# A change to a kernel

A Trainium2 kernel in raw Bass. Each change is traced through the code before it is run; then its result is given, and at the end why.

## The inputs

The reference program's inputs, by name, type and shape:

~~~text
L0_attn_inputs: float32 [8, 512, 128]
L0_attn_wq0: float32 [128, 128]
L0_attn_wq1: float32 [128, 128]
L0_attn_wk0: float32 [128, 128]
L0_attn_wk1: float32 [128, 128]
L0_attn_wv: float32 [128, 128]
L0_attn_wo: float32 [128, 128]
L0_attn_l0: float32 [8]
L0_attn_l1: float32 [8]
L0_attn_l2: float32 [8]
L0_attn_l3: float32 [8]
L0_attn_ln_w: float32 [16, 8]
L0_attn_ln_b: float32 [16, 8]
L0_ffn_gate_w: float32 [128, 4]
L0_ffn_gate_b: float32 [4]
L0_ffn_sw1: float32 [2, 128, 512]
L0_ffn_sb1: float32 [2, 512]
L0_ffn_sw2: float32 [2, 512, 128]
L0_ffn_sb2: float32 [2, 128]
L0_ffn_rw1: float32 [4, 128, 512]
L0_ffn_rb1: float32 [4, 512]
L0_ffn_rw2: float32 [4, 512, 128]
L0_ffn_rb2: float32 [4, 128]
L1_attn_Wq: float32 [128, 128]
L1_attn_bq: float32 [128]
L1_attn_Wk: float32 [128, 128]
L1_attn_bk: float32 [128]
L1_attn_Wv: float32 [128, 128]
L1_attn_bv: float32 [128]
L1_attn_Wo: float32 [128, 128]
L1_attn_bo: float32 [128]
L1_ffn_router_w: float32 [64, 128]
L1_ffn_correction_bias: float32 [64]
L1_ffn_up_w: float32 [64, 128, 64]
L1_ffn_down_w: float32 [64, 64, 128]
L1_ffn_shared_up_w: float32 [128, 256]
L1_ffn_shared_down_w: float32 [256, 128]
L2_attn_ln_w: float32 [128]
L2_attn_ln_b: float32 [128]
L2_attn_Wq: float32 [128, 128]
L2_attn_Wk: float32 [128, 128]
L2_attn_Wv: float32 [128, 256]
L2_attn_conv_q: float32 [128, 4]
L2_attn_conv_k: float32 [128, 4]
L2_attn_conv_v: float32 [256, 4]
L2_attn_Wb: float32 [128, 4]
L2_attn_Wa: float32 [128, 4]
L2_attn_A_log: float32 [4]
L2_attn_dt_bias: float32 [4]
L2_attn_Wg: float32 [128, 256]
L2_attn_norm_w: float32 [64]
L2_attn_Wo: float32 [256, 128]
L2_ffn_gate_w: float32 [128, 8]
L2_ffn_gate_b: float32 [8]
L2_ffn_w1: float32 [8, 128, 512]
L2_ffn_b1: float32 [8, 512]
L2_ffn_w2: float32 [8, 512, 128]
L2_ffn_b2: float32 [8, 128]
L3_attn_Wq: float32 [128, 1024]
L3_attn_Wk: float32 [128, 1024]
L3_attn_Wv: float32 [128, 1024]
L3_attn_Wo: float32 [1024, 128]
L3_attn_bo: float32 [128]
L3_attn_rel_pos_bias: float32 [16, 128]
L3_ffn_w_gate: int32 [384, 128]
L3_ffn_w_up: int32 [384, 128]
L3_ffn_w_down: int32 [128, 384]
~~~

## The kernel

This version passes the check below. Parts that the changes do not touch are left out, as marked.

~~~python
from contextlib import ExitStack, contextmanager
import numpy as np
import concourse.bass as bass
from concourse import mybir
P = 128
D = 128
B, T = 8, 512
NT = B * T // P
QT = T // P
EPS = 1e-5
ALU = mybir.AluOpType
ACT = mybir.ActivationFunctionType
AX = mybir.AxisListType
F32 = mybir.dt.float32
BF16 = mybir.dt.bfloat16
I32 = mybir.dt.int32
class Phase:
    def __init__(self, nc, ctx, name, tail):
        self.nc, self.ctx, self.name, self.sems, self.tail = nc, ctx, name, [], tail
    def sb(self, name, shape, dt=F32):
        return self.ctx.enter_context(self.nc.sbuf_tensor(f"{self.name}_{name}", shape, dt))
    def ps(self, name, shape, dt=F32):
        return self.ctx.enter_context(self.nc.psum_tensor(f"{self.name}_{name}", shape, dt))
    def sem(self, name):
        s = self.ctx.enter_context(self.nc.semaphore(f"{self.name}_{name}"))
        self.sems.append(s)
        return s
@contextmanager
def phase(nc, name):
    with ExitStack() as ctx:
        p = Phase(nc, ctx, name, None)
        yield p
        nums = [s.num for s in p.sems]
        if nums:
            with nc.Block() as block:
                @block.gpsimd
                def _(pool):
                    pool.sem_clear(range(min(nums), max(nums) + 1))
def scaled(eng, n, per, plus=0):
    if isinstance(n, int):
        return n * per + plus
    return eng.snap(n * per + plus)
class Chain:
    def __init__(self, eng, sem, per):
        self.eng, self.sem, self.per, self.k = eng, sem, per, 0
    def step(self, n):
        self.base, self.k = scaled(self.eng, n, self.per), 0
    def did(self, ins):
        self.k += 1
        return ins.then_inc(self.sem, 1)
    def wait(self):
        self.eng.wait_ge(self.sem, self.base + self.k)
    def link(self, ins):
        self.did(ins)
        self.wait()
    def over(self):
        assert self.k == self.per, (self.k, self.per)
def norm_phase(nc, R, name, combine, second=None, store=None):
    with phase(nc, name) as p:
        NV = 2 if second else 1
        per = (QT + 1) * NV + (2 if combine else 0)
        ex = p.sb("ex", [P, 2, T])
        xn = p.sb("xn", [P, 2, QT, D])
        xm = p.sb("xm", [P, 2, QT, D])
        stats = p.sb("stats", [P, 2, QT, 6])
# ... lines 66 to 77 left out
        s_xT = p.sem("xT")
        with nc.Block() as block:
            @block.gpsimd
            def _(pool):
                nc.gpsimd.memset(half[:, :], -0.5).then_inc(s_half, 1)
                pool.wait_ge(s_half, 1)
                with pool.Fori(0, B // 2) as i:
                    for u in range(2):
                        n = i * 2 + u
                        for v in range(NV):
                            pool.wait_ge(s_var, scaled(pool, n, NV, v + 1))
                            nc.gpsimd.tensor_tensor(rs[:, u], ve[:, u], half[:, :], ALU.pow).then_inc(s_rs, 1)
            @block.scalar
            def _(act):
                def body(i, first, last):
# ... lines 93 to 99 left out
                    for u in range(2):
                        n = i * 2 + u
                        for v in range(NV):
# ... lines 103 to 105 left out
                            else:
                                nc.scalar.activation(R.xn2T[:, bass.ds(n * T, T)], pT[:, (v + u * NV) % 2], ACT.Identity,
# ... lines 108 to 182 left out
def project_phase(nc, R, name, wqk, bqk, wv, bv, parts, vtok, qscale=None, mean=None):
    M2 = len(wqk)
    with phase(nc, name) as p:
# ... lines 186 to 195 left out
        s_w = p.sem("w")
# ... lines 197 to 219 left out
        with nc.Block() as block:
            @block.sync
            def _(sp):
# ... lines 223 to 231 left out
                with sp.Fori(0, NBODY) as i:
                    at = At(sp, i)
                    for g in range(2 * M2):
                        u, m = divmod(g, M2)
# ... lines 236 to 329 left out
def attend_phase(nc, R, name, maps, parts, ext, gain, vtok, heads, masks=None, lamb=None, negmax=None):
# ... lines 331 to 338 left out
    IT = UN * QT
    DV = DH + 1
    with phase(nc, name) as p:
# ... lines 342 to 382 left out
        with nc.Block() as block:
# ... lines 384 to 438 left out
            def _(pe):
# ... lines 440 to 442 left out
                def pass1(at, h, r, early):
                    u, (x, j) = h % NB, divmod(r, QT)
# ... lines 445 to 458 left out
                def pass2(at, g, s, early):
                    kt, x = divmod(s, UN)
# ... lines 461 to 516 left out
            def _(act):
                def expo(at, g, s, first):
                    kt, x = divmod(s, UN)
# ... lines 520 to 606 left out
def outproj_phase(nc, R, name, heads, wo, bo=None, ln=None, mask=None):
    with phase(nc, name) as p:
# ... lines 609 to 620 left out
        s_w, s_eps, s_var, s_rs = p.sem("w"), p.sem("eps"), p.sem("var"), p.sem("rs")
# ... lines 622 to 630 left out
        with nc.Block() as block:
            @block.sync
            def _(sp):
                sp.dma_start(w[:, :], wo).then_inc(s_w, 16)
                if bo is not None:
                    sp.dma_start(bt[:, :, :], bo).then_inc(s_w, 16)
                if ln is not None:
                    sp.dma_start(lw[:, 0], ln[0]).then_inc(s_w, 16)
                    sp.dma_start(lw[:, 1], ln[1]).then_inc(s_w, 16)
# ... lines 640 to 724 left out
def lambda_phase(nc, t, lam):
    with phase(nc, "lam") as p:
# ... lines 727 to 731 left out
        with nc.Block() as block:
            @block.sync
            def _(sp):
                for k in range(4):
                    sp.dma_start(l[:, k], t[f"l{k}"].partition_broadcast(P)).then_inc(s_in, 16)
            @block.vector
            def _(dve):
                dve.wait_ge(s_in, 64)
                nc.vector.tensor_tensor(pr[:, :, :], l[:, 0::2], l[:, 1::2], ALU.mult)
                dve.drain()
                nc.vector.reduce_sum(dot[:, :], pr[:, :, :], AX.X).then_inc(s_dot, 1)
                dve.wait_ge(s_e, 1)
                nc.vector.tensor_scalar(e[:, :], e[:, :], 0.8, None, ALU.subtract)
                dve.drain()
                nc.vector.tensor_tensor(lam[:, :], e[:, 0:1], e[:, 1:2], ALU.add)
            @block.scalar
            def _(act):
                act.wait_ge(s_dot, 1)
                nc.scalar.activation(e[:, :], dot[:, :], ACT.Exp).then_inc(s_e, 1)
def layer0_attention(nc, R, t):
    with ExitStack() as ctx:
        keep = lambda name, shape: ctx.enter_context(nc.sbuf_tensor(name, shape, F32))
# ... lines 754 to 759 left out
                      qscale=t["qscale0"])
        attend_phase(nc, R, "att0", 2, parts, t["ext0"], t["gain0"], vtok, heads, masks=t["masks"], lamb=lam)
        outproj_phase(nc, R, "out0", heads, t["wo"], ln=(t["ln_w0"], t["ln_b0"]))
def logits_phase(nc, R, name, gw, gb, NE, lg, xT=None):
    xT = R.xnT if xT is None else xT
    with phase(nc, name) as p:
        w = p.sb("w", [P, NE])
        b = p.sb("b", [NE, 1])
        lT = p.sb("lT", [NE, 2, T])
        pl = p.ps("pl", [P, 2, T])
        pt = p.ps("pt", [P, 2, T])
        s_w, s_l, s_lT, s_t, s_lg = p.sem("w"), p.sem("l"), p.sem("lT"), p.sem("t"), p.sem("lg")
        NBODY = B // 2
        with nc.Block() as block:
            @block.sync
            def _(sp):
                sp.dma_start(w[:, :], gw).then_inc(s_w, 16)
                sp.dma_start(b[:, :], gb).then_inc(s_w, 16)
            @block.tensor
            def _(pe):
                pe.wait_ge(s_w, 32)
                def body(i, first, last):
                    at = At(pe, i)
                    for u in range(2):
# ... lines 784 to 789 stand in the diff
                        pe.nop(nofuse=True)
                        for q in range(QT):
                            ins = nc.tensor.transpose(pt[:, u, q * NE:(q + 1) * NE], lT[:, u, q * P:(q + 1) * P], R.ident[:NE, :NE])
                        ins.then_inc(s_t, 1)
                run_bodies(pe, NBODY, body)
            @block.scalar
            def _(act):
                act.wait_ge(s_w, 32)
                def body(i, first, last):
                    at = At(act, i)
                    for u in range(2):
                        act.wait_ge(s_l, at(2, u + 1))
# ... lines 802 to 807 stand in the diff
                run_bodies(act, NBODY, body)
def top2_phase(nc, R, name, lg, NE, lower, wts, normalise, capacity=None, constants=None):
    with phase(nc, name) as p:
        mx = p.sb("mx", [P, NT, 1])
        sm = p.sb("sm", [P, NT, 1])
        pr = p.sb("pr", [P, NT, NE])
        gt = p.sb("gt", [P, NT, NE * NE])
        eq = p.sb("eq", [P, NT, NE * NE])
        lo = p.sb("lo", [P, NE * NE])
        rank = p.sb("rank", [P, NT, NE])
        s_c, s_sub, s_exp, s_sel, s_cnt = p.sem("c"), p.sem("sub"), p.sem("exp"), p.sem("sel"), p.sem("cnt")
        if capacity:
            tri = p.sb("tri", [P, 2, P])
            cnt = p.sb("cnt", [P, NT, NE])
            tot = p.sb("tot", [P, NT, NE])
            run = p.sb("run", [P, NE, NT])
            one = p.sb("one", [P, NT])
            pc = p.ps("pc", [P, 2, T])
        v3 = lambda a: a.rearrange("p t (e f) -> p t e f", e=NE)
        wide = lambda a: a.broadcast_to([P, NT, NE])
        with nc.Block() as block:
            @block.sync
            def _(sp):
                sp.dma_start(lo[:, :], lower).then_inc(s_c, 16)
                if capacity:
                    sp.dma_start(tri[:, 0], constants["upto"]).then_inc(s_c, 16)
                    sp.dma_start(tri[:, 1], constants["ones"]).then_inc(s_c, 16)
            @block.scalar
            def _(act):
                act.wait_ge(s_sub, 1)
                nc.scalar.activation(pr[:, :, :], pr[:, :, :], ACT.Exp).then_inc(s_exp, 1)
            if capacity:
                @block.tensor
                def _(pe):
                    pe.wait_ge(s_c, 48)
                    pe.wait_ge(s_sel, 1)
                    flat = rank[:, :, :].rearrange("p t e -> p (t e)")
                    nc.tensor.matmul(pc[:, 0, :NT * NE], tri[:, 0], flat, start=True, stop=True)
                    nc.tensor.matmul(pc[:, 1, :NT * NE], tri[:, 1], flat, start=True, stop=True).then_inc(s_cnt, 1)
            @block.vector
            def _(dve):
                def then(ins):
                    dve.drain()
                then(nc.vector.reduce_max(mx[:, :, 0], lg[:, :, :], AX.X))
                nc.vector.tensor_tensor(pr[:, :, :], lg[:, :, :], wide(mx[:, :, :]), ALU.subtract).then_inc(s_sub, 1)
# ... lines 853 to 883 left out
                    then(nc.vector.tensor_tensor(w, w, cnt[:, :, :], ALU.mult))
def turn_weights_phase(nc, R, name, wts, NE, wT, b2=None):
    with phase(nc, name) as p:
        st = p.sb("st", [P, 2, QT, NE])
        wt = p.sb("wt", [NE, 2, T])
        b = p.sb("b", [NE, D]) if b2 is not None else None
        pt = p.ps("pt", [P, 2, T])
        pf = p.ps("pf", [P, 2, T])
        s_b, s_st, s_t, s_wt, s_f, s_out = p.sem("b"), p.sem("st"), p.sem("t"), p.sem("wt"), p.sem("f"), p.sem("out")
        NBODY = B // 2
        with nc.Block() as block:
            if b2 is not None:
                @block.sync
                def _(sp):
                    sp.dma_start(b[:, :], b2).then_inc(s_b, 16)
            @block.vector
            def _(dve):
                if b2 is None:
                    nc.vector.memset(R.f[:, :, :], 0.0)
                def body(i, first, last):
                    at = At(dve, i)
                    for u in range(2):
                        n = i * 2 + u
                        if not first:
# ... lines 908 to 913 stand in the diff
                            nc.vector.tensor_copy(R.f[:, bass.ds(n * QT, QT), :].rearrange("p q d -> p (q d)"), pf[:, u]).then_inc(s_out, 1)
                run_bodies(dve, NBODY, body)
            @block.scalar
            def _(act):
                def body(i, first, last):
                    at = At(act, i)
                    for u in range(2):
                        act.wait_ge(s_t, at(2, u + 1))
                        if b2 is not None:
                            if not first:
                                act.wait_ge(s_f, at(2, u - 1))
                            nc.scalar.activation(wt[:, u], pt[:NE, u], ACT.Copy).then_inc(s_wt, 1)
                        else:
                            nc.scalar.activation(wT[:NE, bass.ds((i * 2 + u) * T, T)], pt[:NE, u], ACT.Copy).then_inc(s_wt, 1)
                run_bodies(act, NBODY, body)
            @block.tensor
            def _(pe):
                if b2 is not None:
                    pe.wait_ge(s_b, 16)
                def body(i, first, last):
                    at = At(pe, i)
                    for u in range(2):
                        pe.wait_ge(s_st, at(2, u + 1))
                        if not first:
                            pe.wait_ge(s_wt, at(2, u - 1))
# ... lines 939 to 944 stand in the diff
                                pe.wait_ge(s_out, at(2, u - 1))
                            for q in range(QT):
                                ins = nc.tensor.matmul(pf[:, u, q * P:(q + 1) * P], wt[:, u, q * P:(q + 1) * P], b[:, :], start=True, stop=True)
                            ins.then_inc(s_f, 1)
                run_bodies(pe, NBODY, body)
def experts_phase(nc, R, name, NE, w1, b1, w2, wts, U=4):
    with phase(nc, name) as p:
        a1 = p.sb("a1", [P, 2, U, P])
        a2 = p.sb("a2", [P, 2, U, D])
        bb = p.sb("bb", [P, NE, U])
        bs = p.sb("bs", [P, 2, U])
        h = p.sb("h", [P, 2, T])
        ws = p.sb("ws", [P, 2, QT, 1])
        ph = p.ps("ph", [P, 2, T])
        po = p.ps("po", [P, 2, T])
        s_b = p.sem("b")
        s_w = [p.sem("w0"), p.sem("w1")]
        s_bs = p.sem("bs")
        s_up = p.sem("up")
        s_h = p.sem("h")
        s_o = p.sem("o")
        s_f = p.sem("f")
        NBODY = NE // 2
        IT = 2 * B
        with nc.Block() as block:
            @block.sync
            def _(sp):
                sp.dma_start(bb[:, :, :], b1).then_inc(s_b, 16)
                def body(i, first, last):
                    at = At(sp, i)
                    for v in range(2):
                        e = i * 2 + v
                        if not first:
                            sp.wait_ge(s_o, at(IT, B * (v - 1)))
                        sp.dma_start(a1[:, v].rearrange("p u f -> p (u f)"), w1[bass.ds(e, 1), :, :].rearrange("o p f -> (o p) f")).then_inc(s_w[v], 16)
                        sp.dma_start(a2[:, v].rearrange("p u f -> p (u f)"), w2[bass.ds(e, 1), :, :].rearrange("o p f -> (o p) f")).then_inc(s_w[v], 16)
                run_bodies(sp, NBODY, body)
            @block.gpsimd
            def _(pool):
                pool.wait_ge(s_b, 16)
                def body(i, first, last):
                    at = At(pool, i)
                    for v in range(2):
                        if not first:
                            pool.wait_ge(s_h, at(IT * U, B * U * (v - 1)))
                        nc.gpsimd.tensor_copy(bs[:, v], bb[:, bass.ds(i * 2 + v, 1), :].rearrange("p o u -> p (o u)")).then_inc(s_bs, 1)
                run_bodies(pool, NBODY, body)
            @block.tensor
            def _(pe):
                def body(i, first, last):
                    at = At(pe, i)
                    def up(g, u):
                        v, b = divmod(g, B)
                        k = g * U + u
                        if not (first and k < 2):
                            pe.wait_ge(s_h, at(IT * U, k - 1))
                        nc.tensor.matmul(ph[:, u % 2], a1[:, v, u], R.xnT[:, b * T:(b + 1) * T], start=True, stop=True).then_inc(s_up, 1)
                    def down(g, u):
                        v, b = divmod(g, B)
                        if u == 0 and not (first and g < 2):
                            pe.wait_ge(s_f, at(IT, g - 1))
                        pe.wait_ge(s_h, at(IT * U, g * U + u + 1))
                        for q in range(QT):
                            ins = nc.tensor.matmul(po[:, g % 2, q * P:(q + 1) * P], h[:, u % 2, q * P:(q + 1) * P], a2[:, v, u],
                                                   start=(u == 0 and q == 0), stop=(u == U - 1), skip_group_check=True)
                        if u == U - 1:
                            ins.then_inc(s_o, 1)
                    for g in range(IT):
                        v = g // B
                        if g % B == 0:
                            pe.wait_ge(s_w[v], at(32, 32))
                        up(g, 0)
                        for u in range(U):
                            if u + 1 < U:
                                up(g, u + 1)
                            down(g, u)
                run_bodies(pe, NBODY, body)
            @block.scalar
            def _(act):
                def body(i, first, last):
                    at = At(act, i)
                    for g in range(IT):
                        v = g // B
                        if g % B == 0:
                            act.wait_ge(s_bs, at(2, v + 1))
                        for u in range(U):
                            k = g * U + u
                            act.wait_ge(s_up, at(IT * U, k + 1))
                            nc.scalar.activation(h[:, u % 2], ph[:, u % 2], ACT.Relu, bias=bs[:, v, u:u + 1]).then_inc(s_h, 1)
                run_bodies(act, NBODY, body)
            @block.vector
            def _(dve):
                def body(i, first, last):
                    at = At(dve, i)
                    for g in range(IT):
                        v, b = divmod(g, B)
                        dve.drain()
                        nc.vector.tensor_copy(ws[:, g % 2], wts[:, b * QT:(b + 1) * QT, bass.ds(i * 2 + v, 1)])
                        dve.drain()
                        dve.wait_ge(s_o, at(IT, g + 1))
                        for q in range(QT):
                            ft = R.f[:, b * QT + q]
# ... lines 1047 to 1050 left out
def layer0_gate(nc, R, t):
    with ExitStack() as ctx:
        lg = ctx.enter_context(nc.sbuf_tensor("lg0", [P, NT, 4], F32))
        wts = ctx.enter_context(nc.sbuf_tensor("wts0", [P, NT, 6], F32))
        logits_phase(nc, R, "lg_0", t["gw0"], t["gb0"], 4, lg)
        top2_phase(nc, R, "top0", lg, 4, t["lower4"], wts, False)
        with phase(nc, "half0") as p:
            with nc.Block() as block:
                @block.vector
                def _(dve):
                    nc.vector.memset(wts[:, :, 4:6], 0.5)
        turn_weights_phase(nc, R, "turn0", wts, 6, None, b2=t["b2_0"])
        experts_phase(nc, R, "ex0", 6, t["w1_0"], t["b1_0"], t["w2_0"], wts)
def pick_phase(nc, R, name, negmax, total, count, mask):
    with phase(nc, name) as p:
        N = B * NH
        GONE = -3.0e38
        sp_ = p.sb("sp", [P, QT, N])
# ... lines 1069 to 1073 left out
        s_sp, s_t, s_mk, s_m = p.sem("sp"), p.sem("t"), p.sem("mk"), p.sem("m")
        scale = DH ** -0.5
        with nc.Block() as block:
            @block.vector
            def _(dve):
# ... lines 1079 to 1088 left out
                full, more = divmod(count, 8)
# ... lines 1090 to 1101 left out
            def _(pe):
                pe.wait_ge(s_sp, 1)
                for q in range(QT):
                    ins = nc.tensor.transpose(pT[:, q * P:(q + 1) * P], sp_[:, q], R.ident[:, :])
                ins.then_inc(s_t, 1)
                pe.wait_ge(s_mk, 1)
                for q in range(QT):
                    ins = nc.tensor.transpose(pM[:, q * P:(q + 1) * P], mk[:, q * P:(q + 1) * P], R.ident[:, :])
                ins.then_inc(s_m, 1)
def layer1_attention(nc, R, t):
    with ExitStack() as ctx:
        keep = lambda name, shape: ctx.enter_context(nc.sbuf_tensor(name, shape, F32))
# ... lines 1114 to 1124 left out
def route_phase(nc, R, name, lg, cbias, comb):
    NE, G, M = 64, 8, 8
    CH = 8
    with phase(nc, name) as p:
# ... lines 1129 to 1147 left out
        with nc.Block() as block:
            @block.sync
            def _(sp):
                sp.dma_start(cb[:, :], cbias[0]).then_inc(s_in, 16)
                sp.dma_start(lo[:, :], cbias[1]).then_inc(s_in, 16)
            @block.scalar
            def _(act):
                nc.scalar.activation(sc[:, :, :], lg[:, :, :], ACT.Sigmoid).then_inc(s_sg, 1)
# ... lines 1156 to 1204 left out
def pairs_phase(nc, R, name, NPAIR, w1, w2, sel, cA, cB):
    NC = cB.shape[0]
    with phase(nc, name) as p:
# ... lines 1208 to 1215 left out
        s_w = [p.sem("w0"), p.sem("w1")]
        s_sel = p.sem("sel")
        s_up = p.sem("up")
# ... lines 1219 to 1224 left out
        IT = 2 * B
        with nc.Block() as block:
# ... lines 1227 to 1259 left out
            def _(pe):
                def body(i, first, last):
                    at = At(pe, i)
                    def up(g, first):
                        v, b = (g // B) % 2, g % B
                        if g % B == 0:
                            pe.wait_ge(s_w[v], at(48, 48 * (g // IT + 1)))
                            pe.wait_ge(s_sel, at(2, g // B + 1))
                        if not (first and g < 2):
                            pe.wait_ge(s_c, at(IT, g - 1))
                        nc.tensor.matmul(ph[:, g % 2], a[:, v, 0], R.xnT[:, b * T:(b + 1) * T], start=True, stop=True)
                        nc.tensor.matmul(pc[:, g % 2], sb_[:, v, 0], cA[:, b * T:(b + 1) * T], start=True, stop=False)
                        nc.tensor.matmul(pc[:, g % 2], sb_[:NC, v, 1], cB[:, b * T:(b + 1) * T], start=False, stop=True).then_inc(s_up, 1)
                    def down(g, first):
                        v = g // B
                        pe.wait_ge(s_h, at(IT, g + 1))
                        if not (first and g < 2):
                            pe.wait_ge(s_f, at(IT, g - 1))
                        for q in range(QT):
                            ins = nc.tensor.matmul(po[:, g % 2, q * P:(q + 1) * P], h[:, g % 2, q * P:(q + 1) * P], a[:, v, 1], start=True, stop=True)
                        ins.then_inc(s_o, 1)
                    if first:
                        up(0, True)
                        up(1, True)
                    for g in range(IT):
                        if not (last and g + 2 >= IT):
                            up(g + 2, first)
                        down(g, first)
                run_bodies(pe, NBODY, body)
            @block.scalar
            def _(act):
                def body(i, first, last):
                    at = At(act, i)
                    for g in range(IT):
                        act.wait_ge(s_up, at(IT, g + 1))
                        if not (first and g < 2):
                            act.wait_ge(s_h, at(IT, g - 1))
                        nc.scalar.activation(r[:, g % 2], ph[:, g % 2], ACT.Relu).then_inc(s_r, 1)
                run_bodies(act, NBODY, body)
# ... lines 1299 to 1320 left out
def layer1_gate(nc, R, t):
    with ExitStack() as ctx:
        keep = lambda name, shape: ctx.enter_context(nc.sbuf_tensor(name, shape, F32))
        lg = keep("lg1", [P, NT, 64])
# ... lines 1325 to 1330 left out
        logits_phase(nc, R, "lg_1", t["rw1"], t["rb1"], 64, lg)
        route_phase(nc, R, "route", lg, (t["cbias"], t["lower8"]), comb)
        with phase(nc, "one1") as p:
            with nc.Block() as block:
# ... lines 1335 to 1350 left out
def layer2_gate(nc, R, t):
    with ExitStack() as ctx:
        lg = ctx.enter_context(nc.sbuf_tensor("lg2", [P, NT, 8], F32))
        wts = ctx.enter_context(nc.sbuf_tensor("wts2", [P, NT, 8], F32))
        logits_phase(nc, R, "lg_2", t["gw2"], t["gb2"], 8, lg)
        top2_phase(nc, R, "top2", lg, 8, t["lower8"], wts, True, capacity=int(1.25 * B * T / 8), constants=t)
        turn_weights_phase(nc, R, "turn2", wts, 8, None, b2=t["b2_2"])
        experts_phase(nc, R, "ex2", 8, t["w1_2"], t["b1_2"], t["w2_2"], wts)
def layer3_gate(nc, R, t):
    U = 3
    with phase(nc, "glu") as p:
        wi = p.sb("wi", [P, 3, U, P], I32)
        w = p.sb("w", [P, 3, U, P])
# ... lines 1364 to 1368 left out
        s_in, s_w, s_up, s_g, s_h, s_d, s_o, s_f = (p.sem(k) for k in ("in", "w", "up", "g", "h", "d", "o", "f"))
        NBODY = B // 2
        IT = 2 * U
        with nc.Block() as block:
            @block.sync
            def _(sp):
                sp.dma_start(wi[:, :, :, :].rearrange("p k u f -> p (k u f)"), t["w3"]).then_inc(s_in, 16)
            @block.scalar
            def _(act):
                def body(i, first, last):
                    at = At(act, i)
                    for k in range(IT):
                        act.wait_ge(s_up, at(IT, k + 1))
                        if not (first and k < 2):
                            act.wait_ge(s_h, at(IT, k - 1))
                        nc.scalar.activation(g[:, k % 2], pg[:, k % 2], ACT.Silu).then_inc(s_g, 1)
                run_bodies(act, NBODY, body)
            @block.tensor
            def _(pe):
                pe.wait_ge(s_w, 1)
                def body(i, first, last):
                    at = At(pe, i)
                    def up(k, first):
                        v, u = divmod(k, U)
                        xb = R.xnT[:, bass.ds((i * 2 + v) * T, T)]
                        if not (first and k < 2):
                            pe.wait_ge(s_h, at(IT, k - 1))
                        nc.tensor.matmul(pg[:, k % 2], w[:, 0, u], xb, start=True, stop=True)
                        nc.tensor.matmul(pu[:, k % 2], w[:, 1, u], xb, start=True, stop=True).then_inc(s_up, 1)
                    def down(k, first):
                        v, u = divmod(k, U)
                        if u == 0 and not first:
                            pe.wait_ge(s_f, at(2, v - 1))
                        pe.wait_ge(s_h, at(IT, k + 1))
                        for q in range(QT):
                            ins = nc.tensor.matmul(po[:, v, q * P:(q + 1) * P], h[:, k % 2, q * P:(q + 1) * P], w[:, 2, u],
                                                   start=(u == 0 and q == 0), stop=(u == U - 1), skip_group_check=True)
                        ins.then_inc(s_d, 1)
                    if first:
                        up(0, True)
                    for k in range(IT):
                        if not (last and k + 1 >= IT):
                            up(k + 1, first)
                        down(k, first)
                run_bodies(pe, NBODY, body)
            @block.vector
            def _(dve):
# ... lines 1416 to 1418 left out
                def body(i, first, last):
# ... lines 1420 to 1427 left out
                    for k in range(IT):
                        if not (last and k + 1 >= IT):
                            hidden(k + 1, first)
                        v, u = divmod(k, U)
                        if u == U - 1:
# ... lines 1433 to 1437 left out
def layer3_attention(nc, R, t):
# ... lines 1439 to 1443 left out
    with phase(nc, "att3") as p:
# ... lines 1445 to 1469 left out
        s_w = [p.sem("w0"), p.sem("w1")]
# ... lines 1471 to 1488 left out
        with nc.Block() as block:
# ... lines 1490 to 1506 left out
            def _(pool):
                nc.gpsimd.memset(q2[:, :, :, :], 0.0).then_inc(s_z, 1)
                pool.wait_ge(s_c, 32)
                def body(i, first, last):
                    at = At(pool, i)
                    for u in range(2):
                        if not first:
                            pool.wait_ge(s_mx, at(ROWS, IR * (u - 1)))
                        nc.gpsimd.tensor_copy(bias[:, u], allbias[:, bass.ds(i % 4 * 2 + u, 1), :].rearrange("p o f -> p (o f)")).then_inc(s_b, 1)
                run_bodies(pool, COUNT, body)
            @block.tensor
            def _(pe):
# ... lines 1519 to 1573 left out
                def body(i, first, last):
# ... lines 1575 to 1582 left out
                    for r in range(ROWS):
                        m, rr = divmod(r, IR)
# ... lines 1585 to 1600 left out
            def _(act):
# ... lines 1602 to 1633 left out
                def body(i, first, last):
# ... lines 1635 to 1642 left out
                    for r in range(ROWS):
                        m, rr = divmod(r, IR)
# ... lines 1645 to 1656 left out
            def _(dve):
# ... lines 1658 to 1691 left out
                def body(i, first, last):
# ... lines 1693 to 1696 left out
                    for r in range(ROWS):
                        m, rr = divmod(r, IR)
# ... lines 1699 to 1708 left out
H2, HK, HV, C = 4, 32, 64, 32
NC2 = T // C
HALF = B // 2
def decay_phase(nc, R, name, lg, ab, a_log):
    with phase(nc, name) as p:
        W4 = [P, NT, H2]
        z, az, e, s, s2, q = (p.sb(k, W4) for k in ("z", "az", "e", "s", "s2", "q"))
        al = p.sb("al", [P, H2])
        s_c, s_al, s_e, s_az, s_g = (p.sem(k) for k in ("c", "al", "e", "az", "g"))
        with nc.Block() as block:
            @block.sync
            def _(sp):
                sp.dma_start(al[:, :], a_log).then_inc(s_c, 16)
            @block.scalar
            def _(act):
                nc.scalar.activation(ab[:, :, 0], lg[:, :, :H2], ACT.Sigmoid)
                act.wait_ge(s_c, 16)
                nc.scalar.activation(al[:, :], al[:, :], ACT.Exp).then_inc(s_al, 1)
                act.wait_ge(s_az, 1)
                nc.scalar.activation(e[:, :, :], az[:, :, :], ACT.Exp, scale=-1.0).then_inc(s_e, 1)
                act.wait_ge(s_g, 1)
                nc.scalar.activation(ab[:, :, 1], q[:, :, :], ACT.Exp, scale=-1.0)
            @block.vector
            def _(dve):
                def then(ins):
                    dve.drain()
                then(nc.vector.tensor_copy(z[:, :, :], lg[:, :, H2:]))
# ... lines 1736 to 1751 left out
def conv_phase(nc, R, name, w, taps, q, k, v):
    PAD = 3
    with phase(nc, name) as p:
# ... lines 1755 to 1761 left out
        s_w, s_mm, s_raw, s_conv, s_silu, s_turn, s_v = (p.sem(n) for n in ("w", "mm", "raw", "conv", "silu", "turn", "v"))
        IT = 8
        with nc.Block() as block:
            @block.sync
            def _(sp):
                sp.dma_start(ws[:, :, :], w).then_inc(s_w, 16)
                sp.dma_start(ts[:, :, :], taps).then_inc(s_w, 16)
            @block.tensor
            def _(pe):
                pe.wait_ge(s_w, 32)
                def body(i, first, last):
                    at = At(pe, i)
                    for g in range(IT):
                        u, m = divmod(g, 4)
                        if not (first and g < 2):
                            pe.wait_ge(s_raw, at(IT, g - 1))
                        nc.tensor.matmul(ps[:, g % 2], ws[:, m], R.xn2T[:, bass.ds((i + u * HALF) * T, T)], start=True, stop=True).then_inc(s_mm, 1)
                run_bodies(pe, HALF, body)
            @block.scalar
            def _(act):
# ... lines 1782 to 1786 left out
                def silu(at, i, g, first):
                    u, m = divmod(g, 4)
# ... lines 1789 to 1806 left out
            def _(dve):
# ... lines 1808 to 1821 left out
                def turn(at, g, back, first):
                    u, m = divmod(g, 4)
# ... lines 1824 to 1840 left out
            def _(pool):
                def body(i, first, last):
                    at = At(pool, i)
                    for u in range(2):
                        for m in range(2):
                            pool.wait_ge(s_turn, at(4, 2 * u + m + 1))
                            dst = v[u][:, bass.ds(i * (NC2 * HV // D), NC2 * HV // D), :].rearrange("p n (c d) -> p (n c) d", d=HV)
                            nc.gpsimd.tensor_copy(dst[:, :, m * 32:(m + 1) * 32], vt[:, m].rearrange("p (c i) -> p c i", i=C)).then_inc(s_v, 1)
                run_bodies(pool, HALF, body)
def unit_phase(nc, R, name, q, k, hblk):
    with phase(nc, name) as p:
# ... lines 1852 to 1857 left out
        with nc.Block() as block:
            @block.sync
            def _(sp):
                sp.dma_start(ones[:, :], hblk).then_inc(s_c, 16)
# ... lines 1862 to 1874 left out
            def _(pe):
                pe.wait_ge(s_c, 16)
                def body(i, first, last):
                    at = At(pe, i)
                    for m in range(2):
                        pe.wait_ge(s_sq, at(2, m + 1))
                        if not first:
                            pe.wait_ge(s_rt, at(2, m - 1))
                        nc.tensor.matmul(ps[:, m], ones[:, :], sq[:, m], start=True, stop=True).then_inc(s_ss, 1)
                run_bodies(pe, B, body)
            @block.scalar
            def _(act):
                act.wait_ge(s_eps, 1)
                def body(i, first, last):
                    at = At(act, i)
                    for m in range(2):
                        act.wait_ge(s_ss, at(2, m + 1))
                        if not first:
                            act.wait_ge(s_un, at(2, m - 1))
                        nc.scalar.activation(rt[:, m], ps[:, m], ACT.Sqrt, bias=eps[:, m:m + 1], scale=1.0 if m else float(HK)).then_inc(s_rt, 1)
                run_bodies(act, B, body)
# ... lines 1896 to 1907 left out
def chunks_phase(nc, R, name, ab, q, k, kd, inv, at_, last_g, tiles):
    LV = (2, 4, 8, 16)
    with phase(nc, name) as p:
# ... lines 1911 to 1936 left out
        def blocks(dst, lhs, rhs):
            for c in range(NC2):
                for h in range(H2):
# ... lines 1940 to 1942 left out
        with nc.Block() as block:
            @block.sync
            def _(sp):
                sp.dma_start(cs[:, :, :], tiles).then_inc(s_c, 16)
# ... lines 1947 to 1995 left out
            def _(dve):
# ... lines 1997 to 2001 left out
                def repeat(at, i, u, first):
                    if not first:
                        dve.wait_ge(s_row, at(2, u - 1))
                    src = ab[:, bass.ds((i * 2 + u) * QT, QT), :, :]
                    for m in range(2):
                        for h in range(H2):
# ... lines 2008 to 2054 left out
def recur_phase(nc, R, name, q, k, kd, inv, at_, last_g, v):
    with phase(nc, name) as p:
# ... lines 2057 to 2061 left out
        U = p.sb("U", [P, 2, HALF, HV])
# ... lines 2063 to 2069 left out
        s_A, s_R, s_U, s_Uc, s_Sd, s_S, s_O, s_Oc = (p.sem(n) for n in ("A", "R", "U", "Uc", "Sd", "S", "O", "Oc"))
        IT = 4
# ... lines 2072 to 2076 left out
        with nc.Block() as block:
            @block.gpsimd
            def _(pool):
                def body(i, first, last):
                    at = At(pool, i)
                    for n in range(IT):
                        cc, g = divmod(n, 2)
# ... lines 2084 to 2090 left out
            def _(pe):
                def small(dst, lhs, rhs):
                    pe.nop(nofuse=True)
                    for b in range(HALF):
                        for h in range(H2):
# ... lines 2096 to 2098 left out
                def body(i, first, last):
# ... lines 2100 to 2102 left out
                    for cc in range(2):
# ... lines 2104 to 2115 left out
                        for g in range(2):
                            n = cc * 2 + g
                            pe.wait_ge(s_Uc, at(IT, n + 1))
                            small(w4(pS[:, g]), st[:, n, 2], U[:, g]).then_inc(s_Sd, 1)
                        for g in range(2):
# ... lines 2121 to 2124 left out
                            for b in range(HALF):
                                for h in range(H2):
                                    r = slice(h * 32, h * 32 + 32)
                                    nc.tensor.matmul(w4(pO[:, g])[r, b], st[r, n, 1, b], S[r, g, cc, b], start=True, stop=False)
                                    ins = nc.tensor.matmul(w4(pO[:, g])[r, b], st[r, n, 4, b], U[r, g, b], start=False, stop=True)
# ... lines 2130 to 2132 left out
            def _(act):
                def fix(at, i, n, first, ahead):
                    cc, g = divmod(n % IT, 2)
# ... lines 2136 to 2140 left out
                def body(i, first, last):
# ... lines 2142 to 2145 left out
                    for cc in range(2):
                        for g in range(2):
# ... lines 2148 to 2151 left out
                            nc.scalar.activation(U[:, g], w4(pU[:, g]), ACT.Copy).then_inc(s_Uc, 1)
# ... lines 2153 to 2187 left out
def output2_phase(nc, R, name, o, wg, nw, wo, xn, y_all):
    with phase(nc, name) as p:
# ... lines 2190 to 2201 left out
        py = p.ps("py", [P, 2, T])
        s_w, s_eps, s_g, s_sg, s_ss, s_rt, s_gt, s_y, s_o = (p.sem(n) for n in ("w", "eps", "g", "sg", "ss", "rt", "gt", "y", "o"))
        s_x = [p.sem("x0"), p.sem("x1")]
        with nc.Block() as block:
# ... lines 2206 to 2218 left out
            def _(pe):
                pe.wait_ge(s_w, 48)
                def gates(at, i, u, first, back=0):
                    if not first:
                        pe.wait_ge(s_sg, at(2, u - 1))
                    for m in range(2):
                        ins = nc.tensor.matmul(pg[:, u * 2 + m], wgs[:, m], R.xn2T[:, bass.ds((i + u * HALF) * T, T)], start=True, stop=True)
# ... lines 2226 to 2277 left out
                        dve.wait_ge(s_sg, at(2, u + 1))
                        if not first:
                            dve.wait_ge(s_y, at(2, u - 1))
                        for m in range(2):
                            ins = V.scalar_tensor_tensor(out=gt[:, u, m], in0=ot[:, m], scalar=nws[:, m:m + 1], in1=sg[:, u, m], op0=ALU.mult, op1=ALU.mult)
                        ins.then_inc(s_gt, 1)
                        dve.drain()
                    for u in range(2):
                        dve.wait_ge(s_y, at(2, u + 1))
                        dve.wait_ge(s_x[u], at(16, 16))
                        V.tensor_tensor(y_all[:, bass.ds((i + u * HALF) * T, T)], py[:, u], xr[:, u].rearrange("p q d -> p (q d)"), ALU.add).then_inc(s_o, 1)
                run_bodies(dve, HALF, body)
def layer2_attention(nc, R, t):
    with ExitStack() as ctx:
        keep = lambda name, shape: ctx.enter_context(nc.sbuf_tensor(name, shape, F32))
        park = {n: nc.dram_tensor(f"park_{n}", (P, NT, D), F32).ap() for n in "xsf"}
        lg = keep("lg2a", [P, NT, 2 * H2])
        ab = keep("ab", [P, NT, 2, H2])
        last_g = keep("last_g", [P, B, NC2])
        kd, inv, at_ = keep("kd", [P, B * T]), keep("inv", [P, B * T]), keep("at", [P, B * T])
        with phase(nc, "park") as p:
            s_out = p.sem("out")
            with nc.Block() as block:
                @block.sync
# ... lines 2302 to 2310 stand in the diff
        conv_phase(nc, R, "conv", t["w2a"], t["taps"], q, k, v)
        unit_phase(nc, R, "unit", q, k, t["hblk"])
        chunks_phase(nc, R, "chunks", ab, q, k, kd, inv, at_, last_g, t["tiles2"])
        recur_phase(nc, R, "recur", q, k, kd, inv, at_, last_g, v)
        output2_phase(nc, R, "out2", v, t["wg2"], t["nw2"], t["wo2"], park["s"], q)
        with phase(nc, "unpark") as p:
            s_in = p.sem("in")
            with nc.Block() as block:
                @block.sync
                def _(sp):
                    for n in "xf":
                        sp.dma_start({"x": R.x, "f": R.f}[n][:, :, :], park[n]).then_inc(s_in, 16)
                    sp.wait_ge(s_in, 32)
                @block.vector
                def _(dve):
                    nc.vector.tensor_copy(R.s[:, :, :].rearrange("p n d -> p (n d)"), q)
def layer0(nc, R, t, before):
    norm_phase(nc, R, "norm0", before)
    layer0_attention(nc, R, t)
    layer0_gate(nc, R, t)
def layer1(nc, R, t, before):
    norm_phase(nc, R, "norm1", before)
    layer1_attention(nc, R, t)
    layer1_gate(nc, R, t)
def layer2(nc, R, t, before):
    with ExitStack() as ctx:
        R.xn2T = ctx.enter_context(nc.sbuf_tensor("xn2T", [P, B * T], F32))
        wb = ctx.enter_context(nc.sbuf_tensor("ln2", [P, 2], F32))
        with phase(nc, "ln2w") as p:
            s_w = p.sem("w")
            with nc.Block() as block:
                @block.sync
                def _(sp):
                    sp.dma_start(wb[:, :], t["ln2"]).then_inc(s_w, 16)
                    sp.wait_ge(s_w, 16)
# ... lines 2346 to 2353 left out
def layout(inp):
# ... lines 2355 to 2377 left out
        e, _, ff = w1.shape
# ... lines 2379 to 2393 left out
    up = inp["L1_ffn_up_w"].reshape(32, 2, P, 64).transpose(0, 2, 1, 3).reshape(32, P, P)
    t["up1"] = np.concatenate([up, inp["L1_ffn_shared_up_w"].reshape(P, 2, P).transpose(1, 0, 2)])
# ... lines 2396 to 2407 left out
    g, u, dn = (inp[f"L3_ffn_w_{k}"] for k in ("gate", "up", "down"))
# ... lines 2409 to 2415 left out
    t["wba"] = f(np.concatenate([inp["L2_attn_Wb"], inp["L2_attn_Wa"]], 1))
    t["bba"] = np.concatenate([np.zeros(H2, np.float32), inp["L2_attn_dt_bias"]])[:, None]
    t["alog"] = rows(inp["L2_attn_A_log"][None], H2)
    t["ln2"] = f(np.stack([inp["L2_attn_ln_w"], inp["L2_attn_ln_b"]], 1))
    order = np.arange(H2 * HV).reshape(H2, 2, 32).transpose(1, 0, 2)
# ... lines 2421 to 2423 left out
    t["hblk"] = np.kron(np.eye(H2, dtype=np.float32), np.ones((32, 32), np.float32))
    t["wg2"] = f(blocks(inp["L2_attn_Wg"]))
    t["nw2"] = f(np.tile(inp["L2_attn_norm_w"].reshape(2, 1, 32), (1, H2, 1)).reshape(2, P).T)
# ... lines 2427 to 2430 left out
    t["tiles2"] = f(np.tile(np.stack(consts, 1).astype(np.float32), (H2, 1, 1)))
# ... lines 2432 to 2434 left out
def program(nc, t, out, layers=(0, 1, 2, 3), dbg=None):
    with ExitStack() as ctx:
        R = Resident()
        def keep(name, shape, dt=F32):
            return ctx.enter_context(nc.sbuf_tensor(name, shape, dt))
        R.x = keep("x", [P, NT, D])
        R.xnT = keep("xnT", [P, B * T])
        R.s = keep("s", [P, NT, D])
        R.f = keep("f", [P, NT, D])
        R.ident = keep("ident", [P, P])
# ... lines 2445 to 2449 left out
def load_phase(nc, R, t):
    with phase(nc, "load") as p:
        s_in = p.sem("in")
        with nc.Block() as block:
            @block.sync
            def _(sp):
                xs = t["x"].rearrange("b (q p) d -> p (b q) d", p=P)
                for h in range(4):
                    sp.dma_start(R.x[:, h * 8:(h + 1) * 8, :], xs[:, h * 8:(h + 1) * 8, :]).then_inc(s_in, 16)
                sp.dma_start(R.ident[:, :], t["ident"]).then_inc(s_in, 16)
                sp.wait_ge(s_in, 80)
def final_phase(nc, R, out):
    with phase(nc, "final") as p:
# ... lines 2463 to 2465 left out
        with nc.Block() as block:
            @block.scalar
            def _(act):
                for n in range(B):
                    if n >= 2:
                        act.wait_ge(s_dve, 2 * (n - 1))
                    nc.scalar.activation(ex[:, n % 2], R.f[:, n * QT:(n + 1) * QT, :].rearrange("p a d -> p (a d)"),
                                         ACT.Silu).then_inc(s_exp, 1)
            @block.vector
            def _(dve):
                c = Chain(dve, s_dve, 2)
                for n in range(B):
                    c.step(n)
                    e = ex[:, n % 2]
                    s, x = (a[:, n * QT:(n + 1) * QT, :].rearrange("p a d -> p (a d)") for a in (R.s, R.x))
                    dve.wait_ge(s_exp, n + 1)
                    c.link(nc.vector.tensor_tensor(e, e, s, ALU.mult))
                    c.did(nc.vector.tensor_tensor(x, e, x, ALU.add))
            @block.sync
            def _(sp):
                for n in range(B):
                    sp.wait_ge(s_dve, 2 * (n + 1))
                    sp.dma_start(od[:, n * QT:(n + 1) * QT, :], R.x[:, n * QT:(n + 1) * QT, :]).then_inc(s_out, 16)
                sp.wait_ge(s_out, 16 * B)
# ... lines 2490 to 2504 left out
~~~

## The check

Each version is built for the chip and then run in the instruction-level simulator with its race detector on. The run must end, and the outputs must be finite and agree with the reference within bounds. A version can fail by a data race, a semaphore race, a deadlock, NaN or inf, wrong values, a read of memory that it has not written, or a refusal by the build. The simulator fills memory that was never written with NaN and refuses most reads of bytes that still belong to an earlier tile.

## Change 1, to the kernel above

~~~diff
--- before.py
+++ after.py
@@ -784,6 +784,7 @@
                         if not first:
                             pe.wait_ge(s_lT, at(2, u - 1))
                         nc.tensor.matmul(pl[:NE, u], w[:, :], xT[:, bass.ds((i * 2 + u) * T, T)], start=True, stop=True).then_inc(s_l, 1)
+                    for u in range(2):
                         pe.wait_ge(s_lT, at(2, u + 1))
                         if not first:
                             pe.wait_ge(s_lg, at(2, u - 1))
@@ -802,6 +803,7 @@
                         if not first:
                             act.wait_ge(s_t, at(2, u - 1))
                         nc.scalar.activation(lT[:, u], pl[:NE, u], ACT.Identity, bias=b[:, :]).then_inc(s_lT, 1)
+                    for u in range(2):
                         act.wait_ge(s_t, at(2, u + 1))
                         nc.scalar.activation(lg[:, bass.ds((i * 2 + u) * QT, QT), :],
                                              pt[:, u, :QT * NE].rearrange("p (q e) -> p q e", e=NE), ACT.Copy).then_inc(s_lg, 1)
@@ -908,6 +910,8 @@
                             dve.wait_ge(s_t, at(2, u - 1))
                         dve.nop(nofuse=True)
                         nc.vector.tensor_copy(st[:, u], wts[:, bass.ds(n * QT, QT), :]).then_inc(s_st, 1)
+                    for u in range(2):
+                        n = i * 2 + u
                         if b2 is not None:
                             dve.wait_ge(s_f, at(2, u + 1))
                             dve.nop(nofuse=True)
@@ -939,6 +943,7 @@
                         for q in range(QT):
                             ins = nc.tensor.transpose(pt[:NE, u, q * P:(q + 1) * P], st[:, u, q], R.ident[:, :])
                         ins.then_inc(s_t, 1)
+                    for u in range(2):
                         if b2 is not None:
                             pe.wait_ge(s_wt, at(2, u + 1))
                             if not first:
@@ -2302,9 +2307,12 @@
                 def _(sp):
                     for n in "xsf":
                         sp.dma_start(park[n], {"x": R.x, "s": R.s, "f": R.f}[n][:, :, :]).then_inc(s_out, 16)
+            logits_phase(nc, R, "lg_2a", t["wba"], t["bba"], 2 * H2, lg, xT=R.xn2T)
+            decay_phase(nc, R, "decay", lg, ab, t["alog"])
+            with nc.Block() as block:
+                @block.sync
+                def _(sp):
                     sp.wait_ge(s_out, 48)
-        logits_phase(nc, R, "lg_2a", t["wba"], t["bba"], 2 * H2, lg, xT=R.xn2T)
-        decay_phase(nc, R, "decay", lg, ab, t["alog"])
         q = R.xnT[:, :]
         k = R.f[:, :, :].rearrange("p n d -> p (n d)")
         v = (R.x, R.s)
~~~

### Trace

1. Hunks in order.
   - logits PE: the `u` loop splits after the `s_l` matmul. It touches `pl`, `pt` (two 2 KiB banks each, one per `u`), `lT`, `s_l`, `s_lT`, `s_lg`, `s_t`.
   - logits ACT: the loop splits after the `lT` activation.
   - turn_weights DVE: it splits after the `st` copy, and `n` is recomputed for the `R.f` copy.
   - turn_weights PE: it splits after the `s_t` transposes, before the `pf` matmuls.
   - layer2_attention: `lg_2a` and `decay` move inside the `park` phase, between the block that issues the three DMAs and a new block that waits `s_out` 48.

2. Logits, first body. PE issues mm0 (`s_l`=1) and mm1 (`s_l`=2) into separate banks, then waits `s_lT`≥1. ACT waits `s_l`≥1 and writes `lT[:, 0]` (`s_lT`=1), then waits `s_l`≥2 and writes `lT[:, 1]` (`s_lT`=2). Only afterwards does ACT wait `s_t`≥1. PE's transposes need nothing from ACT's second loop here, so no cycle forms: `s_t` reaches 1 and 2, and `s_lg` 1 and 2.

3. Logits, i=1 (middle trip). Does mm0 overwrite `pl[:, 0]` while ACT reads it? `pe.wait_ge(s_lT, at(2, u - 1))` is 2+0-1 = 1, the increment of body 0's reader of that bank; u=1 waits 2. ACT writing `lT[:, u]` waits `s_t` ≥ 1, 2, body 0's transposes of that half. Transposes into `pt[:, u]` wait `s_lG`-style counts on `s_lg` of 1 and 2, the copies out of that bank.

4. Correction to the name in step 3: that semaphore is `s_lg`. In the last body, i=3, the waits are `s_lT`≥6 for mm0 (body 2 leaves 6 in all, its u=0 giving 5). Recount: at(2,-1) with i=3 is 5, exactly body 2's u=0. The totals end at 8 on every semaphore, so nothing is left waiting. While PE transposes into `pt[:, 1]`, ACT reads `pt[:, 0]`, a different bank, and `pl` is separate again.

5. turn_weights, first body with `b2`. DVE writes `st` 0 and 1 (`s_st` 1, 2). PE transposes both (`s_t` 1, 2). ACT, unchanged, writes `wt` 0 and 1 (`s_wt` 1, 2). PE then waits `s_wt`≥1, 2 and multiplies (`s_f` 1, 2). DVE waits `s_f` and copies to `R.f` (`s_out` 1, 2). No engine waits for something later on its own queue.

6. turn_weights, i=1 and i=3. Does DVE rewrite `st[:, u]` too early? It waits `s_t` at 2i+u-1: 1, 2, then 5, 6, the transposes of the previous body for that half. `pt[:, u]` is guarded by `s_wt` at the same counts, `wt[:, u]` by `s_f` in ACT, `pf[:, u]` by `s_out`. Each count equals the previous body's increment for the same `u`, so one `u` per bank remains safe.

7. Is `n` stale in the DVE second loop? `n = i * 2 + u` is set again there, so `R.f` blocks 2i and 2i+1 get `pf[:, 0]` and `pf[:, 1]`. With `b2=None` the new loops contain only a false Python `if`; ACT still drains `pt`, and `s_wt` guards it.

8. Park. Can a moved phase overwrite a DMA source in flight? The DMAs read `R.x`, `R.s`, `R.f`. `lg_2a` reads `R.xn2T`, `R.ident`, its weights, and writes `lg` and its own tiles; the printed part of `decay` uses `lg`, `ab`, and its tiles. Decay's lines 1736 to 1751 are left out, but neither `R.x` nor its partners are passed as arguments. `conv` writes `v = (R.x, R.s)`, and comes after the block with `sp.wait_ge(s_out, 48)`. The three increments sum to 48, so only full landing satisfies it; the Trainium skill's DMA page says a partial value tells nothing, and no partial value is used.

9. Could a nested `sem_clear(range(min(nums), max(nums) + 1))` hit `s_out`? `s_out` stays allocated before the nested semaphores are taken, so none of them is `s_out`; it would be caught only if the numbers straddled it. The printed code takes each phase's numbers as one run, and nothing printed shows a straddle. `s_out` itself is cleared after the waiting block.

10. `lg` and `ab` are allocated before `park`, and `xn2T` in `layer2`, so no name is used early. Nested tiles coexist with no new SBUF tile.

11. Weighing: no fault was found. The riskiest new access is the compute overlapping the park DMAs; it is closed by disjoint buffers and `sp.wait_ge(s_out, 48)` before `conv_phase`. The remaining doubt is the clear range. A pass is forecast.

Verdict before the run: it passes the check (chance of passing: 88 in 100).

### Result

The version deadlocked.

~~~text
DeadlockException: Deadlock detected!
simulate(): machine quiescent with 5 timeline(s) still parked — deadlock:
  The program has branches, so an instruction said to be still to come may never run.
  Core 0: SP is stuck at I-19089 (UnconditionalBranch): park_out (Sem125) is 0 and must be >= 48. Everything found on this core that adds to it has run; SP I-18810 (DMACopy, kernel.py:2309) is the last in program order.
  Core 0: DVE is stuck at I-19095 (EventSemaphore): barrier_Pool_Activation_PE_DVE_SP_release (Sem97) is 0 and must be >= 1. PL I-19100 (EventSemaphore, just before kernel.py:38) would add 4, but comes 1 instruction after I-19099, where PL is stuck; 21 more instructions would add to it.
  Core 0: PL is stuck at I-19099 (EventSemaphore, just before kernel.py:38): barrier_Pool_Activation_PE_DVE_SP_gather (Sem96) is 3 and must be >= 4. SP I-19096 (Drain) would add 1, but comes 1 instruction after I-19089, where SP is stuck; 84 more instructions would add to it.
  Core 0: ACT is stuck at I-19091 (EventSemaphore): barrier_Pool_Activation_PE_DVE_SP_release (Sem97) is 0 and must be >= 1. PL I-19100 (EventSemaphore, just before kernel.py:38) would add 4, but comes 1 instruction after I-19099, where PL is stuck; 21 more instructions would add to it.
  Core 0: PE is stuck at I-19093 (EventSemaphore): barrier_Pool_Activation_PE_DVE_SP_release (Sem97) is 0 and must be >= 1. PL I-19100 (EventSemaphore, just before kernel.py:38) would add 4, but comes 1 instruction after I-19099, where PL is stuck; 21 more instructions would add to it.
~~~

## Trying a fix

SP stands at the `sp.wait_ge(s_out, 48)` the change put in a new block: `park_out` (Sem125) is 0, although all that adds to it has run, three DMAs at 16 each, 48. Something therefore zeroed it. `lg_2a` and `decay` now end inside `park`, and each clears `range(min(nums), max(nums) + 1)`. Step 9 saw this line and dismissed it. Holding Sem125 keeps it out of `nums`, but not out of a range whose ends lie either side; the allocator likely hands out such numbers. PL at 3 of 4, and DVE, ACT and PE at the release, only await SP. The nesting sets it off. A repair must clear exactly the semaphores a phase owns; allocating `s_out` elsewhere, while still live, would not bound the range. The printed code has no other such clear.

~~~diff
--- before.py
+++ after.py
@@ -36,5 +36,6 @@
                 @block.gpsimd
                 def _(pool):
-                    pool.sem_clear(range(min(nums), max(nums) + 1))
+                    for num in nums:
+                        pool.sem_clear(range(num, num + 1))
 def scaled(eng, n, per, plus=0):
     if isinstance(n, int):
~~~

Each phase now zeroes only its own numbers, so `park_out` keeps its 48 until the wait has passed and `park` clears it. A range of one number is what a one-semaphore phase already passed. The risk is that a left-out semaphore relied on the wide clear, or that the allocator is not the cause. The buffers the park DMAs read stay unwritten until after the wait, so a pass is likely. Chance of passing: 88 in 100.

The patched version passed the check.

The run confirms the cure: clearing only owned numbers leaves `park_out` alone, and the moved wait and the four loop splits stay, with no order added. Neither run prints the numbers of the inner phases' semaphores, so which of the two inner clears zeroed `park_out` is not shown, and the patched version was not run on a chip. The forecast's buffers that "stay unwritten" rest partly on `decay_phase` lines left out, a guess. The patch gives up the single clear call over a range, in all phases; no other printed place needs mending. The forecast's "must clear exactly" is too strict: a clear that spares every live number of another phase would be enough.

## Why change 1 failed

The code's own range decides: from a phase's lowest number to its highest it clears owned and foreign numbers alike. Before the change the wait stood in the DMAs' own block, ahead of both phases. A chip can be harmed too: the clear is part of the program, and the Trainium skill's hang page lists an unsatisfiable semaphore wait as a cause. Any increment landing before the clear is lost (not run).

The trace in hindsight. Step 9 asked the right question and closed it wrongly. It wrote that the code "takes each phase's numbers as one run" and that "nothing printed shows a straddle". The printed lines take whatever `s.num` each semaphore received and fill the gaps; nothing there makes the numbers consecutive. That no straddle is printed is true, but it does not rule one out. That no nested semaphore is `s_out` was true and beside the point. Its remark that `s_out` is cleared after the waiting block looks only at the outer phase's own clear. The code showed a live outer semaphore, two nested clears before its wait, and a clear safe only if no live number lies in the gaps.

Step 8 also leaned on `R.x` and its partners not being passed as arguments, which proves nothing: `decay_phase(nc, R, ...)` receives `R`, which holds them. Step 11 called the overlap closed by `sp.wait_ge(s_out, 48)`, though that wait is the one the clear made impossible to pass.

The split-loop counts in steps 2 to 7 agree with the printed waits, with step 4's 6 recounted there to 5; its total of 8 "on every semaphore" leaves out `s_w`, which ends at 32.

To carry over. When a phase is nested inside another whose semaphore still has a pending wait, check that the inner phase's clear touches no number that is still live elsewhere; a min-to-max range is safe only if no live number can lie in the gaps.
